# A change to a kernel

A Trainium2 kernel in Tile for eight cores. Each change is traced through the code before it is run; then its result is given, and at the end why.

## The inputs

From the reference program:

~~~python
kernel_name = 'mk_metaformer_d1_conv_nchw256_95ed28'
~~~

The reference program's inputs, by name, type and shape, before any split over the cores:

~~~text
x: bfloat16 [1, 256, 96, 96]
L0_conv_Wq: bfloat16 [256, 256]
L0_conv_bq: bfloat16 [256]
L0_conv_Wk: bfloat16 [256, 256]
L0_conv_bk: bfloat16 [256]
L0_conv_Wv: bfloat16 [256, 256]
L0_conv_bv: bfloat16 [256]
L0_ffn_attention_mask: bfloat16 [8, 1, 1, 4096]
L0_ffn_wr: bfloat16 [256, 1]
L0_ffn_br: bfloat16 [1]
L0_ffn_w1: bfloat16 [256, 1024]
L0_ffn_b1: bfloat16 [1024]
L0_ffn_w2: bfloat16 [1024, 256]
L0_ffn_b2: bfloat16 [256]
~~~

## The kernel

This version passes the check below.

~~~python
import contextlib
import numpy as np
import ml_dtypes
from concourse import mybir, bass
from concourse.libnrt import PhysicalAddress, get_fabric
from concourse.replica_groups import logical_to_physical_core_id
BF = mybir.dt.bfloat16
F32 = mybir.dt.float32
F16 = mybir.dt.float16
ALU = mybir.AluOpType
ACTF = mybir.ActivationFunctionType
AX = mybir.AxisListType
ET = mybir.EngineType
C, H, W = 256, 96, 96
NT = 1152
KSEL = 4607
NF = 23
def input_shard_spec():
    return {}
def _freqs():
    paired = [(0, 0), (0, 1), (1, 0), (1, 1), (1, -1)]
    single = [(-2, l) for l in (-2, -1, 0, 1)] + [(k, -2) for k in (-1, 0, 1)]
    return paired, single
def _bases():
    paired, single = _freqs()
    ana = np.zeros((8, 9, 128, NF), np.float64)
    syn = np.zeros((8, NF, 2, NT), np.float64)
    for r in range(8):
        h = np.concatenate([np.repeat(32 * t + 4 * r + np.arange(4), 96) for t in range(3)])
        w = np.tile(np.arange(96), 12)
        j = 0
        for (k, l) in paired + single:
            th = 2 * np.pi * ((k * h + l * w) % 96) / 96.0
            cs, sn = np.cos(th), np.sin(th)
            is_single = (k, l) in single
            m = 1.0 if (is_single or (k, l) == (0, 0)) else 2.0
            ana[r, :, :, j] = cs.reshape(9, 128)
            syn[r, j, 0] = m * cs
            if is_single:
                syn[r, j, 1] = sn
            j += 1
            if (k, l) == (0, 0):
                continue
            ana[r, :, :, j] = sn.reshape(9, 128)
            syn[r, j, 0] = m * sn
            if is_single:
                syn[r, j, 1] = -cs
            j += 1
        assert j == NF
    b = ml_dtypes.bfloat16
    return ana.transpose(0, 2, 1, 3).astype(b).copy(), syn.astype(b).copy()
def _root_of(arm):
    base = arm.logical - arm.logical % 8
    z = PhysicalAddress.from_phys(logical_to_physical_core_id(base, arm.node_id_4), node_id=arm.node_id_4)
    mask = get_fabric().get_dma_mask(arm.pa.rid, int(arm.pa.se_id), z.rid, int(z.se_id))
    return z, mask
def kernel(tc, ins, outs):
    nc = tc.nc
    x, out = ins["x"], outs[0]
    pre, ffn = "L0_conv_", "L0_ffn_"
    v, a, g, pe = nc.vector, nc.scalar, nc.gpsimd, nc.tensor
    ana_np, syn_np = _bases()
    ana_d = nc.inline_tensor(ana_np, name="ana_basis")
    syn_d = nc.inline_tensor(syn_np, name="syn_basis")
    id_d = nc.inline_tensor(np.eye(128).astype(ml_dtypes.bfloat16), name="ident")
    pcol_d = nc.inline_tensor(np.arange(128, dtype=np.float32).reshape(128, 1).copy(), name="pcol")
    pid = nc.sync.partition_id()
    with (
        tc.sbuf_pool(name="sb", bufs=1) as sb,
        tc.sbuf_pool(name="wk", bufs=3) as wk,
        tc.psum_pool(name="psB", bufs=3) as psB,
        tc.psum_pool(name="psC", bufs=1) as psC,
        tc.manual_schedule(engines={ET.PE, ET.Activation, ET.DVE, ET.Pool, ET.SP}),
    ):
        stack = contextlib.ExitStack()
        psA = stack.enter_context(tc.psum_pool(name="psA", bufs=2))
        def pA(name="pa"):
            return psA.tile([128, 2, 512], F32, name=name, tag="A")
        def fill(ap, n):
            for _ in range(n):
                pe.matmul(ap, ones[:], ones[:, 0:1].to_broadcast([128, ap.shape[-1]]), start=True, stop=True)
        def pB(shape, dt=F32, name="pb"):
            return psB.tile(shape, dt, name=name, tag="B")
        def pC(shape, dt=F32, name="pc"):
            return psC.tile(shape, dt, name=name, tag="C")
        def recip_b(dst, src):
            with nc.allow_low_precision(reason="the factor multiplies bf16 data"):
                v.reciprocal(dst, src)
        ident = sb.tile([128, 128], BF, name="ident")
        a.dma_start(out=ident[:], in_=id_d[:])
        wv_n = sb.tile([128, 2, 256], BF, name="wv_n")
        a.dma_start(out=wv_n[:], in_=ins[pre + "Wv"].rearrange("(q p) c -> p q c", p=128))
        wq_n = sb.tile([128, 2, 256], BF, name="wq_n")
        a.dma_start(out=wq_n[:], in_=ins[pre + "Wq"].rearrange("(q p) c -> p q c", p=128))
        mcol = sb.tile([128, 1], BF, name="mcol")
        v.memset(mcol[:], 1.0 / 256)
        eps1 = sb.tile([128, 1], F32, name="eps1")
        v.memset(eps1[:], 1e-6)
        eps2 = sb.tile([128, 1], F32, name="eps2")
        v.memset(eps2[:], 1e-5)
        m1025 = sb.tile([128, 1], F32, name="m1025")
        v.memset(m1025[:], -1025.0)
        bq_p = sb.tile([2, 261], BF, name="bq_p")
        v.memset(bq_p[:], 1.0)
        ones = sb.tile([128, 128], BF, name="ones")
        v.memset(ones[:], 1.0)
        cmo = sb.tile([128, 128], BF, name="cmo")
        v.memset(cmo[:], -1.0 / 256)
        warm = sb.tile([128, 1], F32, name="warm")
        a.activation(warm[:], eps1[:], ACTF.Sqrt)
        xc = sb.tile([128, 2, 3, 384], BF, name="xc")
        xv = x[0].rearrange("(q p) (t h) w -> p q t (h w)", p=128, t=3)
        for t in range(3):
            nc.sync.dma_start(out=xc[:, :, t, :], in_=xv[:, :, t, bass.ds(pid * 384, 384)])
        rows = sb.tile([14, 128], BF, name="rows")
        nc.sync.dma_start(out=rows[0:8, :], in_=ins[ffn + "b1"].rearrange("(m p) -> m p", p=128))
        nc.sync.dma_start(out=rows[8:10, :], in_=ins[ffn + "b2"].rearrange("(m p) -> m p", p=128))
        nc.sync.dma_start(out=rows[10:12, :], in_=ins[ffn + "wr"].rearrange("(m p) o -> m (p o)", p=128))
        nc.sync.dma_start(out=rows[12:14, :], in_=ins[pre + "bv"].rearrange("(m p) -> m p", p=128))
        ana = sb.tile([128, 9, NF], BF, name="ana")
        nc.sync.dma_start(out=ana[:], in_=ana_d[bass.ds(pid, 1)].rearrange("o p j f -> (o p) j f"))
        w1 = sb.tile([128, 2, 1024], BF, name="w1")
        nc.sync.dma_start(out=w1[:], in_=ins[ffn + "w1"].rearrange("(q p) n -> p q n", p=128))
        syn = sb.tile([NF, 2, 3, 384], BF, name="syn")
        nc.sync.dma_start(out=syn[:], in_=syn_d[bass.ds(pid, 1)].rearrange("o p j (t f) -> (o p) j t f", t=3))
        nc.sync.dma_start(out=bq_p[0:1, 3:259], in_=ins[pre + "bq"].rearrange("(o n) -> o n", o=1))
        br_b = sb.tile([128, 1], BF, name="br_b")
        nc.sync.dma_start(out=br_b[:], in_=ins[ffn + "br"].rearrange("(o n) -> o n", o=1).to_broadcast([128, 1]))
        pcol = sb.tile([128, 1], F32, name="pcol")
        nc.sync.dma_start(out=pcol[:], in_=pcol_d[:])
        w2 = sb.tile([128, 8, 256], BF, name="w2")
        nc.sync.dma_start(out=w2[:], in_=ins[ffn + "w2"].rearrange("(m p) n -> p m n", p=128))
        mmall = sb.tile([128, 8, 3, 4], F32, name="mmall")
        fall = sb.tile([128, 8, 2, NF], F32, name="fall")
        call = [sb.tile([128, 8, 3 if i == 0 else 1], F32, name=f"call{i}") for i in range(3)]
        big = sb.tile([128, 6, 7, 384], BF, name="big")
        with tc.collective(
            replica_groups=[list(range(8))],
            shared_outs=[mmall[:], fall[:], *[c_[:] for c_ in call], big[:]],
            sems=11,
        ) as cc:
            sems = cc.sems
            cmd = sb.tile([128, 128], BF, name="cmd")
            v.tensor_scalar(cmd[:], ident[:], -1.0 / 256, None, ALU.add)
            identh = sb.tile([128, 128], F16, name="identh")
            v.tensor_copy(identh[:], ident[:])
            pwm = pB([128, 512], name="pwm")
            fill(pwm[:], 7)
            def transposed(dst, src):
                pt = pB([128, 2, 256], BF, name="pt")
                for qc in range(2):
                    for qo in range(2):
                        pe.transpose(pt[:, qc, qo * 128:(qo + 1) * 128], src[:, qo, qc * 128:(qc + 1) * 128], ident[:])
                a.copy(dst, pt[:])
            wqt = sb.tile([128, 2, 261], BF, name="wqt")
            wvt = sb.tile([128, 2, 256], BF, name="wvt")
            wvc = sb.tile([128, 2, 256], BF, name="wvc")
            def center(dst, srcs):
                for qo in range(2):
                    for qi in range(2):
                        pe.matmul(dst(qo), (cmd if qo == qi else cmo)[:], srcs(qi), start=(qi == 0), stop=(qi == 1))
            mm = sb.tile([128, 3, 4], F32, name="mm")
            aab = sb.tile([128, 2, 3, 384], F16, name="aab")
            st1 = sb.tile([128, 9, 2], F32, name="st1")
            m2 = sb.tile([128, 9], F32, name="m2")
            sd = sb.tile([128, 9], F32, name="sd")
            rstd1 = sb.tile([128, 9], BF, name="rstd1")
            rb = sb.tile([128, 3, 384], BF, name="rb")
            xn = sb.tile([128, 2, 3, 384], BF, name="xn")
            xsq = [wk.tile([128, 2, 384], BF, name="xsq") for _ in range(3)]
            ax = [wk.tile([128, 2, 384], BF, name="ax") for _ in range(3)]
            pst = pC([128, 9, 2], name="pst")
            prb = [None] * 3
            def xm_abs(t):
                xm = pA("xm")
                center(lambda q: xm[:, q, 0:384], lambda q: xc[:, q, t, :])
                return xm
            def sums(t):
                for j in range(3):
                    for k, s_ in enumerate((xc[:, :, t, :], xsq[t][:])):
                        for qi in range(2):
                            pe.matmul(pst[:, 3 * t + j, k:k + 1], s_[:, qi, j * 128:(j + 1) * 128], mcol[:], start=(qi == 0), stop=(qi == 1))
            def var(sl):
                v.tensor_copy(st1[:, sl, :], pst[:, sl, :])
                v.tensor_tensor(m2[:, sl], st1[:, sl, 0], st1[:, sl, 0], ALU.mult)
                v.tensor_tensor(m2[:, sl], st1[:, sl, 1], m2[:, sl], ALU.subtract)
                a.activation(sd[:, sl], m2[:, sl], ACTF.Sqrt, bias=eps1[:])
            def bcast(col, dst, idx):
                for n, i in enumerate(idx):
                    pe.matmul(dst[:, n * 128:(n + 1) * 128], col[:, i:i + 1].to_broadcast([128, 128]), ident[:], start=True, stop=True)
            def rstd_rows(t):
                p_ = pB([128, 384], name="prb")
                bcast(rstd1, p_, [3 * t + j for j in range(3)])
                a.copy(rb[:, t, :], p_[:])
            def extremes(t, q):
                s_ = wk.tile([128, 384], F16, name="scr")
                v.tensor_scalar(s_[:], aab[:, q, t, :], 1.0, 0.0, ALU.mult, ALU.max, accum_out=mm[:, t, q:q + 1])
                s_ = wk.tile([128, 384], F16, name="scr")
                v.tensor_scalar(s_[:], aab[:, q, t, :], -1.0, -60000.0, ALU.mult, ALU.max, accum_out=mm[:, t, 2 + q:3 + q])
            def scaled(t):
                v.tensor_tensor(aab[:, :, t, :], ax[t][:], rb[:, t:t + 1, :].to_broadcast([128, 2, 384]), ALU.mult)
            v.tensor_tensor(xsq[0][:], xc[:, :, 0, :], xc[:, :, 0, :], ALU.mult)
            sums(0)
            v.tensor_tensor(xsq[1][:], xc[:, :, 1, :], xc[:, :, 1, :], ALU.mult)
            xm0 = xm_abs(0)
            var(slice(0, 3))
            a.activation(ax[0][:], xm0[:, :, 0:384], ACTF.Abs)
            recip_b(rstd1[:, 0:3], sd[:, 0:3])
            v.tensor_tensor(xsq[2][:], xc[:, :, 2, :], xc[:, :, 2, :], ALU.mult)
            sums(1)
            rstd_rows(0)
            xm1 = xm_abs(1)
            sums(2)
            scaled(0)
            var(slice(3, 9))
            a.activation(ax[1][:], xm1[:, :, 0:384], ACTF.Abs)
            extremes(0, 0)
            recip_b(rstd1[:, 3:9], sd[:, 3:9])
            extremes(0, 1)
            xm2 = xm_abs(2)
            rstd_rows(1)
            rstd_rows(2)
            a.activation(ax[2][:], xm2[:, :, 0:384], ACTF.Abs)
            for t in (1, 2):
                scaled(t)
                extremes(t, 0)
                extremes(t, 1)
            for t in range(3):
                g.tensor_tensor(xn[:, :, t, :], xc[:, :, t, :], rb[:, t:t + 1, :].to_broadcast([128, 2, 384]), ALU.mult)
            i0 = cc.remote_dma_broadcast_einops(mmall[:].rearrange("p r t k -> p r (t k)"), mm[:].rearrange("p t k -> p (t k)"), remote_sem=sems[0], repeat="R p f -> S p R f")
            cc.wait_inc(sems[0], i0, acquire=[mmall[:]])
            pw = pB([128, 14], BF, name="pw")
            pe.transpose(pw[:], rows[:], ident[0:14, 0:14])
            cols = sb.tile([128, 14], F32, name="cols")
            a.copy(cols[:], pw[:])
            transposed(wvt[:], wv_n)
            transposed(wqt[:, :, 3:259], wq_n)
            pv_ = pB([128, 2, 256], name="pvc")
            center(lambda q: pv_[:, q, :], lambda q: wvt[:, q, :])
            a.copy(wvc[:], pv_[:])
            vc = sb.tile([128, 2, 3, 384], BF, name="vc")
            def value(t, eng=None):
                for qo in range(2):
                    pv = pB([128, 384], name="pv")
                    for qi in range(2):
                        pe.matmul(pv[:], wvc[:, qi, qo * 128:(qo + 1) * 128], xn[:, qi, t, :], start=(qi == 0), stop=(qi == 1))
                    a.activation(vc[:, qo, t, :], pv[:], ACTF.Identity, bias=cols[:, 12 + qo:13 + qo])
            value(0)
            value(1)
            g.tensor_copy(wqt[:, :, 0:3], wqt[:, :, 256:259])
            g.tensor_copy(wqt[:, :, 259:261], wqt[:, :, 3:5])
            g.tensor_copy(bq_p[0:1, 0:3], bq_p[0:1, 256:259])
            g.tensor_copy(bq_p[0:1, 259:261], bq_p[0:1, 3:5])
            wrb = sb.tile([128, 2], BF, name="wrb")
            g.tensor_copy(wrb[:], cols[:, 10:12])
            mx = sb.tile([128, 4], F32, name="mx")
            v.tensor_reduce(mx[:], mmall[:].rearrange("p r t k -> p k (r t)"), axis=AX.X, op=ALU.max)
            sc = sb.tile([128, 2], F32, name="sc")
            bi = sb.tile([128, 2], F32, name="bi")
            v.tensor_tensor(sc[:], mx[:, 0:2], mx[:, 2:4], ALU.add)
            v.reciprocal(sc[:], sc[:])
            v.tensor_scalar(sc[:], sc[:], 255.0, None, ALU.mult)
            v.tensor_tensor(bi[:], mx[:, 2:4], sc[:], ALU.mult)
            v.tensor_scalar(bi[:], bi[:], 1024.5 + 1.0 / 4096, None, ALU.add)
            qh = sb.tile([128, 2, 3, 384], F16, name="qh")
            qt = sb.tile([128, 9, 256], BF, name="qt")
            pf = pA("pf")
            pq = [None] * 3
            def quant(t):
                for q in range(2):
                    v.tensor_scalar(qh[:, q, t, :], aab[:, q, t, :], sc[:, q:q + 1], bi[:, q:q + 1], ALU.mult, ALU.add)
                pq[t] = pB([128, 3, 256], F16, name="pq")
                for j in range(3):
                    for q in range(2):
                        pe.transpose(pq[t][:, j, q * 128:(q + 1) * 128], qh[:, q, t, j * 128:(j + 1) * 128], identh[:])
                a.activation(qt[:, 3 * t:3 * t + 2, :], pq[t][:, 0:2, :], ACTF.Identity, bias=m1025[:])
            def dft(t):
                v.tensor_scalar(qt[:, 3 * t + 2, :], pq[t][:, 2, :], -1025.0, None, ALU.add)
                for i in range(3 * t, 3 * t + 3):
                    for q in range(2):
                        pe.matmul(pf[:, q, 0:NF], qt[:, i, q * 128:(q + 1) * 128], ana[:, i, :], start=(i == 0), stop=(i == 8))
            quant(0)
            quant(1)
            dft(0)
            quant(2)
            dft(1)
            dft(2)
            fl = sb.tile([128, 2, NF], F32, name="fl")
            v.tensor_copy(fl[:], pf[:, :, 0:NF])
            i1 = cc.remote_dma_broadcast_einops(fall[:].rearrange("p r q f -> p r (q f)"), fl[:].rearrange("p q f -> p (q f)"), remote_sem=sems[1], repeat="R p f -> S p R f")
            cc.wait_inc(sems[1], i1, acquire=[fall[:]])
            w1c = sb.tile([128, 2, 1024], BF, name="w1c")
            def center_w1(n):
                pw1 = pA("pw1")
                center(lambda q: pw1[:, q, :], lambda q: w1[:, q, n * 512:(n + 1) * 512])
                a.copy(w1c[:, :, n * 512:(n + 1) * 512], pw1[:])
            value(2)
            center_w1(0)
            wsq = sb.tile([128, 2], BF, name="wsq")
            g.tensor_tensor(wsq[:], cols[:, 10:12], cols[:, 10:12], ALU.mult)
            pbd = pC([128, 4], name="pbd")
            for q in range(2):
                pe.matmul(pbd[:, 0:1], ones[:], wsq[:, q:q + 1], start=(q == 0), stop=(q == 1))
            center(lambda q: pbd[:, 1 + q:2 + q], lambda q: wrb[:, q:q + 1])
            nrm = sb.tile([128, 1], F32, name="nrm")
            a.activation(nrm[:], pbd[:, 0:1], ACTF.Sqrt)
            wrc = sb.tile([128, 2], BF, name="wrc")
            a.copy(wrc[:], pbd[:, 1:3])
            brf = sb.tile([128, 1], F32, name="brf")
            g.tensor_copy(brf[:], br_b[:])
            brn = sb.tile([128, 1], F32, name="brn")
            a.activation(brn[:], brf[:], ACTF.Abs)
            bound = sb.tile([128, 1], F32, name="bound")
            g.tensor_scalar(bound[:], nrm[:], 16.5, brn[:], ALU.mult, ALU.add)
            step = sb.tile([128, 3], F32, name="step")
            off = sb.tile([128, 4], F32, name="off")
            g.memset(off[:], 0.0)
            for i in range(3):
                g.tensor_scalar(step[:, i:i + 1], bound[:], 2.0 / 128 ** (i + 1), 1e-30, ALU.mult, ALU.add)
                g.tensor_tensor(off[:, i:i + 1], step[:, i:i + 1], pcol[:], ALU.mult)
            base = sb.tile([128, 1], F32, name="lo0")
            g.tensor_scalar(base[:], bound[:], -1.0, None, ALU.mult)
            thr = sb.tile([128, 1], F32, name="thr0")
            g.tensor_tensor(thr[:], base[:], off[:, 0:1], ALU.add)
            st = {"lo": base, "thr": thr}
            fs = sb.tile([128, 2, NF], F32, name="fs")
            v.tensor_reduce(fs[:].rearrange("p q f -> p (q f)"), fall[:].rearrange("p r q f -> p (q f) r"), axis=AX.X, op=ALU.add)
            fsb = sb.tile([128, 2, NF], BF, name="fsb")
            v.tensor_scalar(fsb[:], fs[:], 1.0 / (H * W), None, ALU.mult)
            pfc = pB([NF, 2, 128], BF, name="pfc")
            for q in range(2):
                pe.transpose(pfc[:, q, :], fsb[:, q, :], ident[:])
            fc = sb.tile([NF, 2, 128], BF, name="fc")
            v.tensor_copy(fc[:], pfc[:])
            center_w1(1)
            fq = sb.tile([128, 2, 3, 384], BF, name="fq")
            x1 = sb.tile([128, 2, 3, 384], BF, name="x1")
            xs = sb.tile([128, 2, 3, 384], BF, name="xs")
            mk = sb.tile([128, 3, 8], BF, name="mk")
            mkx = sb.tile([128, 3, 17, 8], BF, name="mkx")
            mkb = sb.tile([128, 3, 384], BF, name="mkb")
            rb2 = sb.tile([128, 3, 384], BF, name="rb2")
            st2 = sb.tile([128, 9, 3], F32, name="st2")
            v2 = sb.tile([128, 9], F32, name="v2")
            sd2 = sb.tile([128, 9], F32, name="sd2")
            rstd2 = sb.tile([128, 9], BF, name="rstd2")
            w16 = sb.tile([128, 9], F16, name="w16")
            mr2 = sb.tile([128, 9], BF, name="mr2")
            pst2 = pC([128, 9, 3], name="pst2")
            sq, s2 = {}, {}
            def js(j):
                return slice(j * 128, (j + 1) * 128)
            def parts(j, q):
                pri = pA("pri")
                for k in range(2):
                    pe.matmul(pri[:, k, 0:384].rearrange("p (t f) -> p t f", t=3), fc[:, q, :], syn[:, k, :, js(j)], start=True, stop=True)
                sq[j, q] = wk.tile([128, 2, 384], BF, name="sq", bufs=4)
                a.activation(sq[j, q][:], pri[:, :, 0:384], ACTF.Square)
            def magnitude(j, q):
                pm = pB([128, 384], name="pma")
                for k in range(2):
                    pe.matmul(pm[:], ident[:], sq[j, q][:, k, :], start=(k == 0), stop=(k == 1))
                a.activation(fq[:, q, :, js(j)], pm[:].rearrange("p (t f) -> p t f", t=3), ACTF.Sqrt)
            def query(j):
                pQ = pA("pQ")[:].rearrange("p a b -> p (a b)")
                for t in range(3):
                    o0 = (3, 0, 5)[t]
                    dst = pQ[:, t * 256:(t + 1) * 256]
                    pe.matmul(dst, ones[0:2, :], bq_p[:, o0:o0 + 256], start=True, stop=False)
                    for q in range(2):
                        pe.matmul(dst, fq[:, q, t, js(j)], wqt[:, q, o0:o0 + 256], start=False, stop=(q == 1))
                v.tensor_reduce(mk[:, j, :], pQ[:, 0:768].rearrange("p (a b) -> p b a", b=8), axis=AX.X, op=ALU.max)
                v.tensor_copy(mkx[:, j], mk[:, j:j + 1, :].to_broadcast([128, 17, 8]))
            def first(j):
                pm = pB([128, 384], name="pm")
                for t in range(3):
                    s0 = (0, 3, 6)[t]
                    pe.matmul(pm[:, js(t)], mkx[:, j].rearrange("p a b -> p (a b)")[:, s0:s0 + 128], ident[:], start=True, stop=True)
                src = pm
                if j < 2:
                    a.copy(mkb[:, j, :], pm[:])
                    src = mkb[:, j, :]
                vm = wk.tile([128, 2, 3, 128], BF, name="vm")
                for q in range(2):
                    v.tensor_tensor(vm[:, q], vc[:, q, :, js(j)], src[:].rearrange("p (t f) -> p t f", t=3) if j == 2 else src.rearrange("p (t f) -> p t f", t=3), ALU.mult)
                v.tensor_tensor(x1[:, :, :, js(j)], vm[:], xc[:, :, :, js(j)], ALU.add)
                s2[j] = wk.tile([128, 2, 3, 128], BF, name="s2")
                (v if j == 2 else g).tensor_tensor(s2[j][:], x1[:, :, :, js(j)], x1[:, :, :, js(j)], ALU.mult)
            def sums2(j):
                for t in range(3):
                    for k in range(3):
                        for q in range(2):
                            src = s2[j][:, q, t, :] if k == 1 else x1[:, q, t, js(j)]
                            col = wrc[:, q:q + 1] if k == 2 else mcol[:]
                            pe.matmul(pst2[:, 3 * t + j, k:k + 1], src, col, start=(q == 0), stop=(q == 1))
            parts(0, 0)
            parts(0, 1)
            magnitude(0, 0)
            magnitude(0, 1)
            parts(1, 0)
            parts(1, 1)
            query(0)
            magnitude(1, 0)
            magnitude(1, 1)
            parts(2, 0)
            parts(2, 1)
            first(0)
            query(1)
            magnitude(2, 0)
            magnitude(2, 1)
            first(1)
            query(2)
            sums2(0)
            first(2)
            sums2(1)
            sums2(2)
            v.tensor_copy(st2[:], pst2[:])
            v.tensor_tensor(v2[:], st2[:, :, 0], st2[:, :, 0], ALU.mult)
            v.tensor_tensor(v2[:], st2[:, :, 1], v2[:], ALU.subtract)
            a.activation(sd2[:], v2[:], ACTF.Sqrt, bias=eps2[:])
            warm2 = sb.tile([128, 1], F32, name="warm2")
            a.activation(warm2[:], sd2[:, 0:1], ACTF.Gelu_apprx_tanh)
            recip_b(rstd2[:], sd2[:])
            wf = sb.tile([128, 9], F32, name="wf")
            v.tensor_tensor(wf[:], st2[:, :, 2], rstd2[:], ALU.mult)
            v.tensor_scalar(w16[:], wf[:], brf[:], None, ALU.add)
            wb = sb.tile([128, 3, 384], F16, name="wb")
            wsb = sb.tile([128, 3, 384], F32, name="wsb")
            rc = sb.tile([128, 2, 3, 384], BF, name="rc")
            x1s = sb.tile([128, 2, 3, 384], BF, name="x1s")
            stack.close()
            psY = stack.enter_context(tc.psum_pool(name="psY", bufs=4))
            def second(t):
                p_ = pB([128, 384], name="prb2")
                bcast(rstd2, p_, [3 * t + j for j in range(3)])
                v.tensor_copy(rb2[:, t, :], p_[:])
                v.tensor_tensor(xs[:, :, t, :], x1[:, :, t, :], rb2[:, t:t + 1, :].to_broadcast([128, 2, 384]), ALU.mult)
            cnt0 = sb.tile([128, 3], F32, name="cnt0")
            def wrow(t):
                p_ = psY.tile([128, 384], F32, name="pwb", tag="Y")
                for j in range(3):
                    i = 3 * t + j
                    pe.matmul(p_[:, js(j)], w16[:, i:i + 1].to_broadcast([128, 128]), identh[:], start=True, stop=True)
                a.copy(wb[:, t, :], p_[:])
            def wcount(t):
                scr2 = wk.tile([128, 1152], F16, name="scr2")
                v.tensor_scalar(scr2[:, 0:384], wb[:, t, :], st["thr"][:], 0.0, ALU.is_ge, ALU.add, accum_out=cnt0[:, t:t + 1])
            def count(i):
                if i == 0:
                    cnt = cnt0
                else:
                    scr2 = wk.tile([128, 1152], F16, name="scr2")
                    cnt = sb.tile([128, 1], F32, name=f"cnt{i}")
                    v.tensor_scalar(scr2[:], wb[:].rearrange("p t f -> p (t f)"), st["thr"][:], 0.0, ALU.is_ge, ALU.add, accum_out=cnt[:])
                ii = cc.remote_dma_broadcast_einops(call[i][:], cnt[:], remote_sem=sems[2 + i], repeat="R p f -> S p R f")
                cc.wait_inc(sems[2 + i], ii, acquire=[call[i][:]])
                st["lom"] = sb.tile([128, 1], F32, name=f"lom{i}")
                v.tensor_tensor(st["lom"][:], st["lo"][:], step[:, i:i + 1], ALU.subtract)
                st["bse"] = sb.tile([128, 1], F32, name=f"bse{i}")
                v.tensor_tensor(st["bse"][:], st["lom"][:], off[:, i + 1:i + 2], ALU.add)
            def narrow(i):
                tot = sb.tile([128, 1], F32, name=f"tot{i}")
                v.tensor_reduce(tot[:], call[i][:].rearrange("p r o -> p (r o)"), axis=AX.X, op=ALU.add)
                ind = sb.tile([128, 1], BF, name=f"ind{i}")
                v.tensor_scalar(ind[:], tot[:], float(KSEL), None, ALU.is_ge)
                pn = pC([128, 1], name="pn")
                pe.matmul(pn[:], ones[:], ind[:], start=True, stop=True)
                st["thr"] = sb.tile([128, 1], F32, name=f"thr{i + 1}")
                v.tensor_scalar(st["thr"][:], pn[:], step[:, i:i + 1], st["bse"][:], ALU.mult, ALU.add)
                if i < 2:
                    st["lo"] = sb.tile([128, 1], F32, name=f"lo{i + 1}")
                    v.tensor_scalar(st["lo"][:], pn[:], step[:, i:i + 1], st["lom"][:], ALU.mult, ALU.add)
            def resid_a(t):
                g.tensor_tensor(x1s[:, :, t, :], x1[:, :, t, :], xs[:, :, t, :], ALU.add)
            def resid_b(t, qs=(0, 1)):
                pm = pB([128, 384], name="pmr")
                bcast(mr2, pm, [3 * t + j for j in range(3)])
                for q in qs:
                    v.tensor_tensor(rc[:, q, t, :], x1s[:, q, t, :], pm[:], ALU.subtract)
            ov = out[0].rearrange("(q p) h w -> p q (h w)", p=128)
            ywl, keep = {}, sb.tile([128, 384], BF, name="keep")
            def before(t, q):
                ywl[t, q] = wk.tile([128, 384], BF, name="ywp")
                v.scalar_tensor_tensor(ywl[t, q][:], yl[t, q][:], cols[:, 8 + q:9 + q], wb[:, t, :], ALU.add, ALU.mult)
            def keep_mask(t):
                v.tensor_scalar(keep[:], wb[:, t, :], st["thr"][:], None, ALU.is_ge)
            def finish(t, q):
                yw = wk.tile([128, 384], BF, name="yw")
                if (t, q) in ywl:
                    v.tensor_tensor(yw[:], ywl[t, q][:], keep[:], ALU.mult)
                else:
                    v.scalar_tensor_tensor(yw[:], yl[t, q][:], cols[:, 8 + q:9 + q], wsb[:, t, :], ALU.add, ALU.mult)
                res = sb.tile([128, 384], BF, name=f"res{t}{q}")
                v.tensor_tensor(res[:], yw[:], rc[:, q, t, :], ALU.add)
                n = 2 * t + q
                for arm in tc.SwitchCoreId([ET.Pool], n=128):
                    z, mask = _root_of(arm)
                    r = arm.logical % 8
                    if r == 0:
                        cc.wait_inc(sems[5 + n], 80, acquire=[big[:, n]])
                    else:
                        cc.remote_dma(big[:, n, r - 1, :], res[:], remote_sem=sems[5 + n], pid=z.pnc, routing_id=z.rid, dma_engine_mask=mask)
                o0 = t * 3072
                for arm in tc.SwitchCoreId([ET.SP], n=128):
                    if arm.logical % 8 == 0:
                        nc.sync.dma_start(out=ov[:, q, o0:o0 + 384], in_=res[:])
                        nc.sync.dma_start(out=ov[:, q, o0 + 384:o0 + 3072], in_=big[:, n].rearrange("p r f -> p (r f)"))
            def select(t):
                v.scalar_tensor_tensor(wsb[:, t, :], wb[:, t, :], st["thr"][:], wb[:, t, :], ALU.is_ge, ALU.mult)
            second(0)
            for t in range(3):
                wrow(t)
            for t in range(3):
                wcount(t)
            count(0)
            v.tensor_tensor(mr2[:], st2[:, :, 0], rstd2[:], ALU.mult)
            resid_a(0)
            hooks = {
                (0, 1): lambda: second(1),
                (0, 3): lambda: (narrow(0), count(1), resid_a(1)),
                (0, 4): lambda: second(2),
                (0, 7): lambda: (narrow(1), count(2), resid_a(2)),
                (1, 0): lambda: resid_b(0),
                (1, 2): lambda: (before(0, 0), narrow(2), keep_mask(0), finish(0, 0), select(1), resid_b(1)),
                (1, 6): lambda: (before(0, 1), finish(0, 1), select(2), resid_b(2)),
                (2, 2): lambda: finish(1, 0),
                (2, 6): lambda: finish(1, 1),
            }
            hsl, yl = {}, {}
            def up(t, m):
                if m == 0:
                    hsl[t] = sb.tile([128, 8, 384], BF, name="hs", tag="hs", bufs=2)
                ph = pB([128, 384], name="ph")
                for q in range(2):
                    pe.matmul(ph[:], w1c[:, q, m * 128:(m + 1) * 128], xs[:, q, t, :], start=(q == 0), stop=(q == 1))
                a.activation(hsl[t][:, m, :], ph[:], ACTF.Gelu_apprx_tanh, bias=cols[:, m:m + 1])
            def down(t, m, q):
                if m == 0:
                    yl[t, q] = psY.tile([128, 384], F32, name="y", tag="Y")
                pe.matmul(yl[t, q][:], w2[:, m, q * 128:(q + 1) * 128], hsl[t][:, m, :], start=(m == 0), stop=(m == 7))
            seq = [(t, m) for t in range(3) for m in range(8)]
            LAG, LAG1 = 2, 6
            for n in range(len(seq) + LAG1):
                if n < len(seq):
                    if seq[n] in hooks:
                        hooks[seq[n]]()
                    up(*seq[n])
                if LAG <= n < len(seq) + LAG:
                    down(*seq[n - LAG], 0)
                if n == len(seq) + LAG - 1:
                    finish(2, 0)
                if n >= LAG1:
                    down(*seq[n - LAG1], 1)
            finish(2, 1)
            stack.close()
~~~

## The check

Each version is built for the chip and then run in the instruction-level simulator with its race detector on. The run must end, and the outputs must be finite and agree with the reference within bounds. A version can fail by a data race, a semaphore race, a deadlock, NaN or inf, wrong values, a read of memory that it has not written, or a refusal by the build. The simulator fills memory that was never written with NaN and refuses most reads of bytes that still belong to an earlier tile. Tile gives a tile its slot at its first write; tiles of one tag take their slots in the order in which the code first writes them, while other ready work may be reordered; a deadlock over slots is found when the kernel is built.

## Change 1, to the kernel above

~~~diff
--- before.py
+++ after.py
@@ -100,8 +100,9 @@
         v.memset(eps2[:], 1e-5)
         m1025 = sb.tile([128, 1], F32, name="m1025")
         v.memset(m1025[:], -1025.0)
-        bq_p = sb.tile([2, 261], BF, name="bq_p")
-        v.memset(bq_p[:], 1.0)
+        bq_p = sb.tile([1, 261], BF, name="bq_p")
+        bq3 = sb.tile([2, 768], BF, name="bq3")
+        g.memset(bq3[:], 1.0)
         ones = sb.tile([128, 128], BF, name="ones")
         v.memset(ones[:], 1.0)
         cmo = sb.tile([128, 128], BF, name="cmo")
@@ -145,13 +146,15 @@
             identh = sb.tile([128, 128], F16, name="identh")
             v.tensor_copy(identh[:], ident[:])
             pwm = pB([128, 512], name="pwm")
-            fill(pwm[:], 7)
-            def transposed(dst, src):
+            fill(pwm[:], 9)
+            def transposes(src):
                 pt = pB([128, 2, 256], BF, name="pt")
                 for qc in range(2):
                     for qo in range(2):
                         pe.transpose(pt[:, qc, qo * 128:(qo + 1) * 128], src[:, qo, qc * 128:(qc + 1) * 128], ident[:])
-                a.copy(dst, pt[:])
+                return pt
+            def filler(n):
+                fill(pB([128, 512], name="pwm")[:], n)
             wqt = sb.tile([128, 2, 261], BF, name="wqt")
             wvt = sb.tile([128, 2, 256], BF, name="wvt")
             wvc = sb.tile([128, 2, 256], BF, name="wvc")
@@ -192,39 +195,53 @@
                 p_ = pB([128, 384], name="prb")
                 bcast(rstd1, p_, [3 * t + j for j in range(3)])
                 a.copy(rb[:, t, :], p_[:])
-            def extremes(t, q):
+            def extremes(t, q, k):
                 s_ = wk.tile([128, 384], F16, name="scr")
-                v.tensor_scalar(s_[:], aab[:, q, t, :], 1.0, 0.0, ALU.mult, ALU.max, accum_out=mm[:, t, q:q + 1])
-                s_ = wk.tile([128, 384], F16, name="scr")
-                v.tensor_scalar(s_[:], aab[:, q, t, :], -1.0, -60000.0, ALU.mult, ALU.max, accum_out=mm[:, t, 2 + q:3 + q])
+                if k == 0:
+                    v.tensor_scalar(s_[:], aab[:, q, t, :], 1.0 / 255, 0.0, ALU.mult, ALU.max, accum_out=mm[:, t, q:q + 1])
+                else:
+                    v.tensor_scalar(s_[:], aab[:, q, t, :], -1.0 / 255, -60000.0, ALU.mult, ALU.max, accum_out=mm[:, t, 2 + q:3 + q])
             def scaled(t):
                 v.tensor_tensor(aab[:, :, t, :], ax[t][:], rb[:, t:t + 1, :].to_broadcast([128, 2, 384]), ALU.mult)
+            def scaled_q(t, q):
+                v.tensor_tensor(aab[:, q, t, :], ax[t][:, q, :], rb[:, t, :], ALU.mult)
+            s12 = slice(3, 9)
             v.tensor_tensor(xsq[0][:], xc[:, :, 0, :], xc[:, :, 0, :], ALU.mult)
             sums(0)
             v.tensor_tensor(xsq[1][:], xc[:, :, 1, :], xc[:, :, 1, :], ALU.mult)
             xm0 = xm_abs(0)
             var(slice(0, 3))
-            a.activation(ax[0][:], xm0[:, :, 0:384], ACTF.Abs)
+            a.activation(ax[0][:, 0, :], xm0[:, 0, 0:384], ACTF.Abs)
             recip_b(rstd1[:, 0:3], sd[:, 0:3])
             v.tensor_tensor(xsq[2][:], xc[:, :, 2, :], xc[:, :, 2, :], ALU.mult)
+            pt_v = transposes(wv_n)
             sums(1)
             rstd_rows(0)
             xm1 = xm_abs(1)
             sums(2)
-            scaled(0)
-            var(slice(3, 9))
+            a.activation(ax[0][:, 1, :], xm0[:, 1, 0:384], ACTF.Abs)
+            scaled_q(0, 0)
+            extremes(0, 0, 0)
+            v.tensor_copy(st1[:, s12, :], pst[:, s12, :])
+            extremes(0, 0, 1)
+            v.tensor_tensor(m2[:, s12], st1[:, s12, 0], st1[:, s12, 0], ALU.mult)
+            scaled_q(0, 1)
+            v.tensor_tensor(m2[:, s12], st1[:, s12, 1], m2[:, s12], ALU.subtract)
             a.activation(ax[1][:], xm1[:, :, 0:384], ACTF.Abs)
-            extremes(0, 0)
-            recip_b(rstd1[:, 3:9], sd[:, 3:9])
-            extremes(0, 1)
+            a.activation(sd[:, s12], m2[:, s12], ACTF.Sqrt, bias=eps1[:])
+            extremes(0, 1, 0)
+            recip_b(rstd1[:, s12], sd[:, s12])
+            extremes(0, 1, 1)
             xm2 = xm_abs(2)
             rstd_rows(1)
+            a.activation(ax[2][:], xm2[:, :, 0:384], ACTF.Abs)
             rstd_rows(2)
-            a.activation(ax[2][:], xm2[:, :, 0:384], ACTF.Abs)
+            a.copy(wvt[:], pt_v[:])
             for t in (1, 2):
                 scaled(t)
-                extremes(t, 0)
-                extremes(t, 1)
+                for q in range(2):
+                    extremes(t, q, 0)
+                    extremes(t, q, 1)
             for t in range(3):
                 g.tensor_tensor(xn[:, :, t, :], xc[:, :, t, :], rb[:, t:t + 1, :].to_broadcast([128, 2, 384]), ALU.mult)
             i0 = cc.remote_dma_broadcast_einops(mmall[:].rearrange("p r t k -> p r (t k)"), mm[:].rearrange("p t k -> p (t k)"), remote_sem=sems[0], repeat="R p f -> S p R f")
@@ -233,8 +250,9 @@
             pe.transpose(pw[:], rows[:], ident[0:14, 0:14])
             cols = sb.tile([128, 14], F32, name="cols")
             a.copy(cols[:], pw[:])
-            transposed(wvt[:], wv_n)
-            transposed(wqt[:, :, 3:259], wq_n)
+            pt_q = transposes(wq_n)
+            a.copy(wqt[:, :, 3:259], pt_q[:])
+            filler(3)
             pv_ = pB([128, 2, 256], name="pvc")
             center(lambda q: pv_[:, q, :], lambda q: wvt[:, q, :])
             a.copy(wvc[:], pv_[:])
@@ -245,12 +263,22 @@
                     for qi in range(2):
                         pe.matmul(pv[:], wvc[:, qi, qo * 128:(qo + 1) * 128], xn[:, qi, t, :], start=(qi == 0), stop=(qi == 1))
                     a.activation(vc[:, qo, t, :], pv[:], ACTF.Identity, bias=cols[:, 12 + qo:13 + qo])
+            w1c = sb.tile([128, 2, 1024], BF, name="w1c")
+            def center_w1(n, copy):
+                pw1 = pA("pw1")
+                center(lambda q: pw1[:, q, :], lambda q: w1[:, q, n * 512:(n + 1) * 512])
+                copy(w1c[:, :, n * 512:(n + 1) * 512], pw1[:])
             value(0)
+            filler(2)
             value(1)
+            center_w1(0, a.copy)
+            filler(3)
             g.tensor_copy(wqt[:, :, 0:3], wqt[:, :, 256:259])
             g.tensor_copy(wqt[:, :, 259:261], wqt[:, :, 3:5])
             g.tensor_copy(bq_p[0:1, 0:3], bq_p[0:1, 256:259])
             g.tensor_copy(bq_p[0:1, 259:261], bq_p[0:1, 3:5])
+            for t, o0 in enumerate((3, 0, 5)):
+                g.tensor_copy(bq3[0:1, t * 256:(t + 1) * 256], bq_p[0:1, o0:o0 + 256])
             wrb = sb.tile([128, 2], BF, name="wrb")
             g.tensor_copy(wrb[:], cols[:, 10:12])
             mx = sb.tile([128, 4], F32, name="mx")
@@ -259,9 +287,8 @@
             bi = sb.tile([128, 2], F32, name="bi")
             v.tensor_tensor(sc[:], mx[:, 0:2], mx[:, 2:4], ALU.add)
             v.reciprocal(sc[:], sc[:])
-            v.tensor_scalar(sc[:], sc[:], 255.0, None, ALU.mult)
             v.tensor_tensor(bi[:], mx[:, 2:4], sc[:], ALU.mult)
-            v.tensor_scalar(bi[:], bi[:], 1024.5 + 1.0 / 4096, None, ALU.add)
+            v.tensor_scalar(bi[:], bi[:], 255.0, 1024.5 + 1.0 / 4096, ALU.mult, ALU.add)
             qh = sb.tile([128, 2, 3, 384], F16, name="qh")
             qt = sb.tile([128, 9, 256], BF, name="qt")
             pf = pA("pf")
@@ -273,29 +300,30 @@
                 for j in range(3):
                     for q in range(2):
                         pe.transpose(pq[t][:, j, q * 128:(q + 1) * 128], qh[:, q, t, j * 128:(j + 1) * 128], identh[:])
-                a.activation(qt[:, 3 * t:3 * t + 2, :], pq[t][:, 0:2, :], ACTF.Identity, bias=m1025[:])
+            def unbias(t):
+                if t == 1:
+                    a.activation(qt[:, 3 * t:3 * t + 3, :], pq[t][:], ACTF.Identity, bias=m1025[:])
+                else:
+                    v.tensor_scalar(qt[:, 3 * t:3 * t + 3, :], pq[t][:], -1025.0, None, ALU.add)
             def dft(t):
-                v.tensor_scalar(qt[:, 3 * t + 2, :], pq[t][:, 2, :], -1025.0, None, ALU.add)
                 for i in range(3 * t, 3 * t + 3):
                     for q in range(2):
                         pe.matmul(pf[:, q, 0:NF], qt[:, i, q * 128:(q + 1) * 128], ana[:, i, :], start=(i == 0), stop=(i == 8))
             quant(0)
             quant(1)
+            unbias(0)
+            unbias(1)
+            quant(2)
             dft(0)
-            quant(2)
             dft(1)
+            unbias(2)
             dft(2)
             fl = sb.tile([128, 2, NF], F32, name="fl")
             v.tensor_copy(fl[:], pf[:, :, 0:NF])
             i1 = cc.remote_dma_broadcast_einops(fall[:].rearrange("p r q f -> p r (q f)"), fl[:].rearrange("p q f -> p (q f)"), remote_sem=sems[1], repeat="R p f -> S p R f")
             cc.wait_inc(sems[1], i1, acquire=[fall[:]])
-            w1c = sb.tile([128, 2, 1024], BF, name="w1c")
-            def center_w1(n):
-                pw1 = pA("pw1")
-                center(lambda q: pw1[:, q, :], lambda q: w1[:, q, n * 512:(n + 1) * 512])
-                a.copy(w1c[:, :, n * 512:(n + 1) * 512], pw1[:])
             value(2)
-            center_w1(0)
+            center_w1(1, a.copy)
             wsq = sb.tile([128, 2], BF, name="wsq")
             g.tensor_tensor(wsq[:], cols[:, 10:12], cols[:, 10:12], ALU.mult)
             pbd = pC([128, 4], name="pbd")
@@ -327,12 +355,12 @@
             v.tensor_reduce(fs[:].rearrange("p q f -> p (q f)"), fall[:].rearrange("p r q f -> p (q f) r"), axis=AX.X, op=ALU.add)
             fsb = sb.tile([128, 2, NF], BF, name="fsb")
             v.tensor_scalar(fsb[:], fs[:], 1.0 / (H * W), None, ALU.mult)
+            filler(5)
             pfc = pB([NF, 2, 128], BF, name="pfc")
             for q in range(2):
                 pe.transpose(pfc[:, q, :], fsb[:, q, :], ident[:])
             fc = sb.tile([NF, 2, 128], BF, name="fc")
             v.tensor_copy(fc[:], pfc[:])
-            center_w1(1)
             fq = sb.tile([128, 2, 3, 384], BF, name="fq")
             x1 = sb.tile([128, 2, 3, 384], BF, name="x1")
             xs = sb.tile([128, 2, 3, 384], BF, name="xs")
@@ -363,12 +391,12 @@
                 a.activation(fq[:, q, :, js(j)], pm[:].rearrange("p (t f) -> p t f", t=3), ACTF.Sqrt)
             def query(j):
                 pQ = pA("pQ")[:].rearrange("p a b -> p (a b)")
-                for t in range(3):
-                    o0 = (3, 0, 5)[t]
-                    dst = pQ[:, t * 256:(t + 1) * 256]
-                    pe.matmul(dst, ones[0:2, :], bq_p[:, o0:o0 + 256], start=True, stop=False)
-                    for q in range(2):
-                        pe.matmul(dst, fq[:, q, t, js(j)], wqt[:, q, o0:o0 + 256], start=False, stop=(q == 1))
+                pe.matmul(pQ[:, 0:512], ones[0:2, :], bq3[:, 0:512], start=True, stop=False)
+                pe.matmul(pQ[:, 512:768], ones[0:2, :], bq3[:, 512:768], start=True, stop=False)
+                for q in range(2):
+                    for t in (0, 2, 1):
+                        o0 = (3, 0, 5)[t]
+                        pe.matmul(pQ[:, t * 256:(t + 1) * 256], fq[:, q, t, js(j)], wqt[:, q, o0:o0 + 256], start=False, stop=(q == 1 and t != 0))
                 v.tensor_reduce(mk[:, j, :], pQ[:, 0:768].rearrange("p (a b) -> p b a", b=8), axis=AX.X, op=ALU.max)
                 v.tensor_copy(mkx[:, j], mk[:, j:j + 1, :].to_broadcast([128, 17, 8]))
             def first(j):
@@ -385,10 +413,14 @@
                     v.tensor_tensor(vm[:, q], vc[:, q, :, js(j)], src[:].rearrange("p (t f) -> p t f", t=3) if j == 2 else src.rearrange("p (t f) -> p t f", t=3), ALU.mult)
                 v.tensor_tensor(x1[:, :, :, js(j)], vm[:], xc[:, :, :, js(j)], ALU.add)
                 s2[j] = wk.tile([128, 2, 3, 128], BF, name="s2")
-                (v if j == 2 else g).tensor_tensor(s2[j][:], x1[:, :, :, js(j)], x1[:, :, :, js(j)], ALU.mult)
+                if j < 2:
+                    g.tensor_tensor(s2[j][:], x1[:, :, :, js(j)], x1[:, :, :, js(j)], ALU.mult)
+                else:
+                    v.tensor_tensor(s2[j][:, 0], x1[:, 0, :, js(j)], x1[:, 0, :, js(j)], ALU.mult)
+                    a.activation(s2[j][:, 1], x1[:, 1, :, js(j)], ACTF.Square)
             def sums2(j):
-                for t in range(3):
-                    for k in range(3):
+                for k in (0, 2, 1):
+                    for t in range(3):
                         for q in range(2):
                             src = s2[j][:, q, t, :] if k == 1 else x1[:, q, t, js(j)]
                             col = wrc[:, q:q + 1] if k == 2 else mcol[:]
@@ -517,13 +549,15 @@
             resid_a(0)
             hooks = {
                 (0, 1): lambda: second(1),
-                (0, 3): lambda: (narrow(0), count(1), resid_a(1)),
-                (0, 4): lambda: second(2),
-                (0, 7): lambda: (narrow(1), count(2), resid_a(2)),
-                (1, 0): lambda: resid_b(0),
-                (1, 2): lambda: (before(0, 0), narrow(2), keep_mask(0), finish(0, 0), select(1), resid_b(1)),
-                (1, 6): lambda: (before(0, 1), finish(0, 1), select(2), resid_b(2)),
+                (0, 4): lambda: (narrow(0), count(1), resid_a(1)),
+                (0, 5): lambda: resid_b(0),
+                (0, 7): lambda: (narrow(1), count(2)),
+                (1, 2): lambda: before(0, 0),
+                (1, 3): lambda: (narrow(2), keep_mask(0), finish(0, 0), select(1)),
+                (1, 4): lambda: (second(2), resid_a(2)),
+                (1, 6): lambda: (before(0, 1), finish(0, 1), select(2), resid_b(1)),
                 (2, 2): lambda: finish(1, 0),
+                (2, 3): lambda: resid_b(2),
                 (2, 6): lambda: finish(1, 1),
             }
             hsl, yl = {}, {}
~~~

### Trace

1. The diff, hunk by hunk.
 - `bq_p` shrinks to [1,261] and loses its memset. `bq3` [2,768] is new, set by `g.memset`.
 - `fill` goes from 7 to 9. `transposes` returns its PSUM tile (tag B). `filler(n)` takes further B tiles.
 - `extremes` gains `k` and a factor 1/255. `scaled_q` is new. The second `var` is written out. `ax[0]` is split in two. `pt_v` is taken early and copied late.
 - `pt_q` is copied in place. `center_w1` (tag A) moves up, and fillers are added.
 - `bq3` row 0 receives three copies. `sc` and `bi` are rescaled. `unbias` is split from `quant` and `dft`.
 - `query` starts one group per bank. `s2[2]` is split between DVE and ACT. `sums2` is reordered over k.
 - Hooks move.

2. Query bias: who writes it? The DMA writes `bq_p[0:1, 3:259]`. Pool then writes 0:3 from 256:259 and 259:261 from 3:5, so all 261 columns are written before the `bq3` copies. These read 3:259, 0:256 and 5:261, all within 261. Row 1 of `bq3` stays 1.0 from the memset, as row 1 of the old `bq_p` did, so `ones[0:2]` still yields bq + 1 and the +1 is preserved. The Pool read-after-write chain lies in one partition, and the tile dependencies cover it. `bq3` costs 1536 bytes per partition. The largest tile, `big`, is 32256 bytes, and the others are mostly 2 to 12 KiB, so space is no concern.

3. Accumulation in `pQ`. The tile is two banks: columns 0:512 in the first, 512:768 in the second. `pQ[:, 0:512]` with `start=True` clears and sets bits for all 512 columns. The second start lies in the other bank and cannot clear the first. Then q=0 adds t=0 (0:256), t=2 (512:768), t=1 (256:512), all with `start=False`, onto set bits; q=1 does the same. The Trainium skill's PSUM page says a matmul without the first flag adds where the bit is set, and that the last flag has no effect on the chip. Stop is set on t=2 in bank two and on t=1, the last matmul in bank one; t=0 has none. Could the reduce read an open group? It reads 0:768 after all eight matmuls, and bank one's final matmul carries the stop. Each output is at most 512 fp32, one bank. Closed.

4. Tag B slots at the start, three of them. First writes: `pwm`, `pt_v`, `prb`0, `prb`1, `prb`2. `pt_v` is held until `a.copy(wvt[:], pt_v[:])`, which ACT issues after the copy of `prb`2. Does `prb`2 wait for `pt_v`?
 - `pwm` is released when its matmuls end, so `prb`1 can take its slot.
 - `prb`0 is released by `a.copy(rb[:, 0, :])`, long before on ACT.
 - Slots come from a free pool, so `prb`2 takes `prb`0's slot while `pt_v` keeps its own. Were slots handed out in strict rotation, `prb`2 would need `pt_v`'s slot and the ACT order would close a cycle. The allocator is described as a free pool, so this closes, with a residue of doubt.

5. Tag A, two slots. `xm0`, `xm1`, then `xm2` needs `xm0` released by the second half, `ax[0][:, 1, :]`. On ACT that follows the first half, the `sd` Sqrt and the `rb` 0 copy. `rb` 0 needs PE `rstd_rows(0)`, issued before `xm1` and `xm2`. No cycle. `pw1`(0) follows `xm1`'s release by `ax[1]`, `pf` follows `xm2`'s by `ax[2]`, and `pw1`(1) takes `pw1`(0)'s slot after its copy while `pf` may still be held. Closed.

6. Statistics for t=1,2. PE runs `sums(1)`, `rstd_rows(0)`, `xm1`, `sums(2)`. DVE has `scaled_q(0, 0)`, one extreme, then the copy of `pst[:, s12, :]`. PE needs from DVE only `rstd1[:, 0:3]` and `xsq[2]`, both earlier on DVE. `scaled_q(0, 1)` needs `ax[0][:, 1, :]`, traced uncycled in step 5. `m2` and `sd` are written before `recip_b(rstd1[:, s12], ...)`. All six `mm` columns per half are written: four per t over q and k, for t=0,1,2. Closed.

7. The factor 1/255. `mx[:, 0:2]` is max/255 and `mx[:, 2:4]` is -min/255; their sum's reciprocal is 255/(max-min), the old `sc`. `bi` is -min/(max-min), then times 255 plus 1024.5+1/4096, the old value. Could the fp16 `scr` round the maxima? `mm` is F32 and VectorE computes in FP32, so the accumulator should not take the fp16 rounding; the Trainium skill does not say so outright. Even rounded, the scale shifts by about 5e-4, a level flipped here and there. Wrong values are unlikely.

8. Quantise and DFT. `pq` holds 1536 bytes, one bank. DVE order is quant 0, quant 1, unbias 0, quant 2, unbias 2; ACT takes unbias 1. PE is three sets of transposes in order, then the DFTs, with quant 2 ahead of `dft(0)`. `pq[2]` needs a third slot, held earlier by `pv` or filler tiles: ACT has emptied the `pv` tiles and fillers have no reader. The next B tile is `value(2)`'s `pv`, freed by unbias 0 or 1, which wait for nothing later. `qt` writes cover `3t:3t+3`. Engines sharing a bank are ordered by the bank-level dependencies. Closed.

9. `value`, the fillers and `center_w1`. `wvt` is copied on ACT before `pv_` reads it. A filler writes `[128, 512]` F32, one bank, reading only `ones`. `w1c` halves 0 and 1 are both written before `up`. `pfc` is unaffected by `filler(5)` beyond a slot. Closed.

10. `s2[2]`: DVE writes q=0, ACT writes q=1 with Square, from bf16 SBUF. Both halves precede `sums2(2)` k=1. In `sums2` each (k,t) column opens and closes with q=0,1 back to back, so a start elsewhere in the bank clears bits but not finished data. Closed.

11. Hooks, with n = 8t+m.
 - `second(1)` n=1, `resid_a(1)` n=4. `second(2)` and `resid_a(2)` n=12, before `up(2,0)` at n=16 reads `xs`.
 - `narrow(0)`, `count(1)` n=4; `narrow(1)`, `count(2)` n=7; `narrow(2)` n=11. Each follows its own count's wait.
 - `before(0, 0)` n=10, after `down(0,7,0)` at n=9. `before(0, 1)` n=14, after `down(0,7,1)` at n=13.
 - `resid_b(0)` n=5 and `finish(0, 0)` n=11; `resid_b(1)` n=14 and `finish(1, 0)` n=18; `resid_b(2)` n=19 and `finish(2, 0)` n=25. `mr2` is set before the loop.
 - `select(1)` n=11, `select(2)` n=14, both after `narrow(2)`.
 - Tag Y: `y`(1,1) first written n=14 is the fourth live tile at worst; `y`(2,0) at n=18 follows `before(0, 0)`. `hs`(2) at n=16 follows n=13. Closed.

12. Semaphores: no index, amount or count of waits changes; `finish` order is still (0,0),(0,1),(1,0),(1,1),(2,0),(2,1) on every core. Closed.

13. Weighing. No step ended in a fault. The riskiest new access is `pt_v`, held across `rstd_rows(2)`; it is closed by `a.copy(rb[:, t, :], p_[:])` for t=0, which frees a slot earlier. The next is the shared group in `pQ`, closed by the start over 0:512. A pass is forecast; the remaining risk is a slot deadlock.

Verdict before the run: it passes the check (chance of passing: 83 in 100).

### Result

The version passed the check.

## Why change 1 passed

A near version read memory that it had not written, or went out of bounds:

~~~text
concourse.bass_interp.WorkerFailure: Worker process crashed during simulation: 1 (exit code 1), 2 (exit code 1), 3 (exit code 1), 4 (exit code 1), 5 (exit code 1), 6 (exit code 1), 7 (exit code 1), 8 (exit code 1)
Worker 1 raised RuntimeError: Attempt to read data for sbuf tensor xs_507 (id: 88) accessed memory that's uninitialized
(The other workers' errors are in this exception's `raised`, and on stderr.)
~~~

From that version to this one:

~~~diff
--- before.py
+++ after.py
@@ -552,8 +552,8 @@
                 (0, 4): lambda: (narrow(0), count(1), resid_a(1)),
                 (0, 5): lambda: resid_b(0),
-                (0, 7): lambda: (narrow(1), count(2), resid_a(2)),
+                (0, 7): lambda: (narrow(1), count(2)),
                 (1, 2): lambda: before(0, 0),
                 (1, 3): lambda: (narrow(2), keep_mask(0), finish(0, 0), select(1)),
-                (1, 4): lambda: second(2),
+                (1, 4): lambda: (second(2), resid_a(2)),
                 (1, 6): lambda: (before(0, 1), finish(0, 1), select(2), resid_b(1)),
                 (2, 2): lambda: finish(1, 0),
~~~

The easiest place to break was the hook table. `resid_a(t)` adds `xs[:, :, t, :]` to `x1`, and `xs[:, :, t, :]` is written only by `second(t)`. Each t writes its own third of `xs`, so running `second(1)` does nothing for t=2.

The change postpones `second(2)` from `(0, 4)` to `(1, 4)`, that is from n=4 to n=12. In the near version `resid_a(2)` stayed at `(0, 7)`, n=7, five trips before its producer. Tile derives dependencies from accesses in the order the code issues them, so a read traced before the first write of its slice has no writer of that slice to wait for. The message names `xs_507` as an sbuf tensor read while uninitialized, on worker 1; all eight workers crashed, and the errors of the other seven are not printed. It does not name the instruction, but the differing lines move nothing except `resid_a(2)`, and that move removes the fault, so `resid_a(2)` is the reader.

In this version `(1, 4): lambda: (second(2), resid_a(2))` issues the write first and the read second, and the Pool add then waits for the VectorE multiply. The later users hold too: `up(2, 0)` at n=16 reads `xs`, and `resid_b(2)` at n=19 reads `x1s`. Before the change, `second(2)` at n=4 preceded `resid_a(2)` at n=7. The rule, write before read in issue order, comes from the code and the message.

On a chip. No chip run of this version is shown, and a pass in the simulator leaves that open.

The trace in hindsight. The forecast was right. Step 11 came nearest: it put "`second(2)` and `resid_a(2)` n=12", but tied `xs` only to `up(2,0)` and never said that `resid_a(2)` reads it. Step 13 ranked `pt_v` and `pQ` as riskiest instead.

Step 2 is false in "the others are mostly 2 to 12 KiB": many are a few bytes, and `hs`, the largest after `big`, is 6144 bytes a slot.

Step 6 is false in "PE needs from DVE only `rstd1[:, 0:3]` and `xsq[2]`": `sums(1)` also reads `xsq[1]`, and `xm_abs(1)` reads `cmd` and `cmo`, all written by VectorE earlier, so its conclusion stands.

For the checker, the pass settles step 4's doubt about a slot deadlock over `pt_v`; on step 7 it shows only that the values stay within the bounds, not whether `accum_out` takes the fp16 rounding.

To carry over. When a hook table of deferred closures is reordered, list for each closure the slice it reads and check that the closure writing that slice, for the same t, is issued earlier or first in the same hook.
